# A change to a kernel

A Trainium2 kernel in raw Bass. Each change is traced through the code before it is run; then its result is given, and at the end why.

## The inputs

From the reference program:

~~~python
kernel_name = 'mk_xattn_seq_d4_seqx_r4_0c6d8c'
~~~

The reference program's inputs, by name, type and shape:

~~~text
x: float32 [2, 1024, 256]
ctx_1024: float32 [2, 77, 256]
mask_1xS2_bf0: bool [1, 77]
L0_xattn_norm1_scale: float32 [256]
L0_xattn_norm2_scale: float32 [256]
L0_xattn_Wq: float32 [256, 256]
L0_xattn_bq: float32 [256]
L0_xattn_Wk: float32 [256, 256]
L0_xattn_bk: float32 [256]
L0_xattn_Wv: float32 [256, 256]
L0_xattn_bv: float32 [256]
L0_xattn_Wz: float32 [256, 256]
L0_xattn_bz: float32 [256]
L0_xattn_Wgz: float32 [256, 256]
L0_xattn_bgz: float32 [256]
L0_xattn_Wgh: float32 [256, 256]
L0_xattn_bgh: float32 [256]
L0_xattn_Wg1: float32 [256, 64]
L0_xattn_bg1: float32 [64]
L0_xattn_Wg2: float32 [64, 256]
L0_xattn_bg2: float32 [256]
L0_xattn_Wgc1: float32 [256, 64]
L0_xattn_bgc1: float32 [64]
L0_xattn_Wgc2: float32 [64, 256]
L0_xattn_bgc2: float32 [256]
L0_xattn_Awq: float32 [256, 256]
L0_xattn_abq: float32 [256]
L0_xattn_Awk: float32 [256, 256]
L0_xattn_abk: float32 [256]
L0_xattn_Awv: float32 [256, 256]
L0_xattn_abv: float32 [256]
L0_xattn_Awo: float32 [256, 256]
L0_xattn_abo: float32 [256]
L0_xattn_Wf1: float32 [256, 1024]
L0_xattn_bf1: float32 [1024]
L0_xattn_Wf2: float32 [1024, 256]
L0_xattn_bf2: float32 [256]
L1_xattn_norm1_w: float32 [256]
L1_xattn_norm1_b: float32 [256]
L1_xattn_norm2_w: float32 [256]
L1_xattn_norm2_b: float32 [256]
L1_xattn_norm3_w: float32 [256]
L1_xattn_norm3_b: float32 [256]
L1_xattn_gamma1: float32 [256]
L1_xattn_gamma2: float32 [256]
L1_xattn_fc1_w: float32 [4, 256]
L1_xattn_fc1_b: float32 [4]
L1_xattn_fc2_w: float32 [256, 4]
L1_xattn_fc2_b: float32 [256]
L2_xattn_Wq: float32 [256, 256]
L2_xattn_bq: float32 [256]
L2_xattn_Wk: float32 [256, 256]
L2_xattn_bk: float32 [256]
L2_xattn_Wv: float32 [256, 256]
L2_xattn_bv: float32 [256]
L2_xattn_Wo: float32 [256, 256]
L2_xattn_ln_gamma: float32 [256]
L2_xattn_ln_beta: float32 [256]
L3_xattn_m_norm_w: float32 [256]
L3_xattn_in_proj_w: float32 [256, 1288]
L3_xattn_conv_w: float32 [768, 4]
L3_xattn_conv_b: float32 [768]
L3_xattn_dt_bias: float32 [8]
L3_xattn_A_log: float32 [8]
L3_xattn_D_skip: float32 [8]
L3_xattn_gnorm_w: float32 [512]
L3_xattn_out_proj_w: float32 [512, 256]
L3_xattn_ca_ln_w: float32 [256]
L3_xattn_ca_ln_b: float32 [256]
L3_xattn_Wq: float32 [256, 256]
L3_xattn_Wk: float32 [256, 256]
L3_xattn_Wv: float32 [256, 256]
L3_xattn_Wo: float32 [256, 256]
~~~

## The kernel

This version passes the check below. Parts that the changes do not touch are left out, as marked.

~~~python
from contextlib import ExitStack
import numpy as np
import concourse.bass as bass
from concourse import mybir
F32 = mybir.dt.float32
BF16 = mybir.dt.bfloat16
I32 = mybir.dt.int32
U8 = mybir.dt.uint8
ALU = mybir.AluOpType
ACT = mybir.ActivationFunctionType
AX = mybir.AxisListType
P = 128
B, S, D, M = 2, 1024, 256, 77
DC = D // P
T = 512
J = S // T
# ... lines 17 to 23 left out
SWEEPS_BF, SWEEPS_F = 2, 3
TOL = 2.0 ** -20
STEEP = 64.0
def layout():
    vec, at = {}, 0
# ... lines 29 to 35 left out
    mats = {}
# ... lines 37 to 40 left out
        mats[name] = (0, at0, at0 + n)
# ... lines 42 to 44 left out
        mats[name] = (1, at1, at1 + n)
# ... lines 46 to 48 left out
        mats[name] = (2, at2, at2 + n)
# ... lines 50 to 55 left out
def constants():
# ... lines 57 to 84 left out
    put("first", r < 12)
# ... lines 86 to 93 left out
def xattn_stack_kernel(nc, xT, ctxT, mask, maskc, vecs, m0, m1, m2, rows6, consts, outT):
    vcol, nvec, mats, sizes = layout()
    with ExitStack() as ctx:
# ... lines 97 to 99 left out
        SHARED = (
# ... lines 101 to 104 left out
            (("gam_mm", 8 * J), ("f2_mm", B * J), ("in_mm1", 10 * J)),
            (("hm", 8 * (SWEEPS_BF + SWEEPS_F + 1)), ("xt_mm0", 8)),
            (("pw", 3), ("hstart", 1), ("xt_mm1", 8)),
# ... lines 108 to 114 stand in the diff
            (("xr", B * J), ("dtr", 1), ("dm1", 8)),
            (("wf1", 2), ("wx0", 8)),
            (("ad", 4), ("iev0", 10 * J)),
# ... lines 118 to 133 left out
            (("d_ln", 2 * B), ("ef0", 2 * J)),
            (("d_r", 2 * B), ("ef1", 2 * J)),
            (("b1_ex", B * J), ("xs0", J)),
# ... lines 137 to 143 stand in the diff
            n = 0
            for name, comes in group:
                before[name], home[name] = n, "_".join(g[0] for g in group)
                n += comes
        STARTED = {"vector": ("opg", "x1", "x3", "y", "xh")}
# ... lines 149 to 154 left out
        def sem(name):
            name = home.get(name, name)
            if name not in sems:
                sems[name] = ctx.enter_context(nc.semaphore(name))
            return sems[name]
        def after(name, n):
            return sem(name), n + before.get(name, 0)
        X = sb("X", [P, DC, B, S])
# ... lines 163 to 165 left out
        WA = sb("WA", [P, sizes[0]])
        WB = sb("WB", [P, sizes[2]])
        KB = sb("KB", [P, B * S])
        VB = sb("VB", [P, B * 12 * P])
        KF = sb("KF", [P, 2, 2, B, M])
        VS = sb("VS", [M, 2, B, D])
# ... lines 172 to 176 left out
        AR = sb("AR", [P, ARENA])
        ps = ctx.enter_context(nc.psum_tensor("ps", [P, 8, 512], F32))
        def cn(name, rows=P):
            return CN[0:rows, CONST[name][0]:CONST[name][1]]
        def v(name, k=0):
            return VC[:, vcol[name][0] + k:vcol[name][0] + k + 1]
        def w(name, chunks):
            which, lo, hi = mats[name]
            return (WA, WA, WB)[which][:, lo:hi].rearrange("p (c n) -> p c n", c=chunks)
        class Carver:
            def __init__(self, at=0):
                self.at = at
            def take(self, *shape, parts=P):
                n = int(np.prod(shape))
                a = AR[0:parts, self.at:self.at + n]
                self.at += n
                assert self.at <= ARENA, self.at
                if len(shape) == 1:
                    return a
                names = "abcdef"[:len(shape)]
                pat = "p (" + " ".join(names) + ") -> p " + " ".join(names)
                return a.rearrange(pat, **{k: s for k, s in zip(names[:-1], shape[:-1])})
        c1 = Carver()
# ... lines 200 to 211 stand in the diff
            "p (c n) -> p c n", c=DC)
        def delta(q):
            at = (VB[:, 2 * DC * T:3 * DC * T], KB[:, DC * T:2 * DC * T])[q // B]
            return at[:, q % B * (DC * T // 2):(q % B + 1) * (DC * T // 2)].bitcast(BF16).rearrange("p (c t) -> p c t", c=DC)
# ... lines 216 to 222 stand in the diff
        assert h4 + DC * B * J * (T + 1) <= sizes[0]
        OKC = sb("OKC", [P, 4])
        AHEAD = ((0, 0), (0, 1), (1, 0))
        VX = [AAB[b] for b in range(B)]
# ... lines 227 to 230 left out
        UX = sb("UX", [P, 4, DC, B])
        c1b = Carver(sweeps_at)
        SQ = [c1b.take(DC, T) for _ in range(B)]
        RT = [c1b.take(T) for _ in range(B)]
        GG = [c1b.take(T) for _ in range(B)]
        UNITS = range(B * J)
        SQR1 = SQ + [c1b.take(DC, T) for _ in range(B)]
        RTR1 = RT + [OPG[:, 0, b, 0:T] for b in range(B)]
        c1c = Carver(DC * B * S)
        GB = [c1c.take(DC, T) for _ in range(B)]
        U0 = [c1c.take(DC * T // 2).bitcast(BF16).rearrange("p (c t) -> p c t", c=DC) for _ in range(B)]
        assert c1c.at <= lower
        c3 = Carver(lower)
        QS = [c3.take(DC, T) for _ in range(B)]
        PX = [c3.take(8 * T + 256) for _ in range(B)]
        PT = [a[:, 0:6 * T].rearrange("p (k t) -> p k t", k=6) for a in PX]
        ST = [c3.take(DC, T) for _ in range(B)]
        PF = [[a[:, 6 * T + k * ROWC * P:6 * T + (k + 1) * ROWC * P] for k in range(2)] for a in PX]
        PTX = [a[0:M, 0:8 * T].rearrange("m (s r t) -> m s r t", s=2, r=4) for a in PX]
# ... lines 250 to 257 stand in the diff
        NXS = KEPT[:, 0:DC * B * M].rearrange("p (c n) -> p c n", c=DC)
        ECA, ECB = (KEPT[:, DC * B * M + k * D:DC * B * M + (k + 1) * D] for k in range(2))
        G6, GS = (KEPT[:, DC * B * M + 2 * D + k * P:DC * B * M + 2 * D + (k + 1) * P] for k in range(2))
        NF = KEPT[0:M, DC * B * M + 2 * D + 2 * P:].rearrange("m (b n) -> m b n", b=B)
        c4 = Carver(DC * B * S)
# ... lines 263 to 271 left out
        assert c4.at <= lower
# ... lines 273 to 278 left out
        USR = c4r.take(B, S)
        YSR = c4r.take(B, S)
# ... lines 281 to 286 left out
        TILES = {0: ((0, 2, 0), (2, 3, 2), (3, 5, 0), (5, 6, 2), (6, 8, 0)),
# ... lines 288 to 300 left out
        XB = [a.rearrange("p (c n) -> p c n", c=XBC) for a in xb]
        CV = [c7.take(XBC, T) for _ in range(B)]
# ... lines 303 to 306 left out
        STATE = [c7.take(DI) for _ in range(B)]
# ... lines 308 to 319 left out
        SQA = [xb[b][:, 0:DC * T].rearrange("p (c t) -> p c t", c=DC) for b in range(B)]
# ... lines 321 to 326 left out
        XT, WX, SE, YT = ([xb[b][:, k:k + 512] for b in range(B)] for k in (1024, 1536, 2048, 2560))
        LAM, ETR, DTR, LR = (ef[0][:, k * T:(k + 1) * T] for k in range(4))
        WR, RR = (ef[1][:, k * T:(k + 1) * T] for k in range(2))
        WM, EEN = (VB[:, k * T:(k + 1) * T].rearrange("p (s n) -> p s n", s=SUB) for k in range(2))
        free = sizes[1]
        SQL = [WA[:, free + b * DC * T:free + (b + 1) * DC * T].rearrange("p (c t) -> p c t", c=DC) for b in range(B)]
        RTL = [WA[:, free + (B * DC + b) * T:free + (B * DC + b + 1) * T] for b in range(B)]
        assert free + (B * DC + B) * T <= sizes[0]
        XL = [KB[:, b * DC * T:(b + 1) * DC * T].rearrange("p (c t) -> p c t", c=DC) for b in range(B)]
# ... lines 336 to 350 left out
            def link(self, ins):
                self.n += 1
                ins.then_inc(self.sem, 1)
                self.eng.wait_ge(self.sem, self.j * self.PER + (self.base + self.n))
# ... lines 355 to 363 left out
        def mm(out, lhsT, rhs, first=True, last=True):
            return nc.tensor.matmul(out, lhsT, rhs, start=first, stop=last)
        def nk(j, per, k):
            return j * per + (k + 1)
        def n2(j, b):
            return nk(j, B, b)
        def tj(j):
            return bass.ds(j * T, T)
# ... lines 372 to 378 left out
        def bank(b, k):
            return ps[:, 4 * b + k, :]
# ... lines 381 to 386 left out
        BS = range(B)
# ... lines 388 to 391 left out
        CQ = w("WqT", 2)
# ... lines 393 to 453 left out
        def prep_act(act, p):
# ... lines 455 to 459 left out
            for k in range(2):
                half = slice(16 * k, 16 * k + 16)
                ins = nc.scalar.activation(VS[:, k, :, :].rearrange("m b (h n) -> m (b h) n", n=32)[:, :, half],
# ... lines 463 to 473 left out
                                            32 ** -0.5 if PARTS[p] == 1 else cn("half")[:, k:k + 1], ALU.add, ALU.mult).then_inc(sem("kv_kb"), 1)
# ... lines 475 to 511 left out
                    last = nc.tensor.transpose(bank(b, 0)[:, s * P:(s + 1) * P], MXP[b][:, s, :], cn("ident"))
# ... lines 513 to 560 left out
                    nc.scalar.activation(RTB[b], RTB[b], ACT.Exp, scale=-1.0).then_inc(sem("att_r"), 1)
# ... lines 562 to 575 left out
        def attn_dve(dve, p, j, meanwhile=None, first=None, then=None, begun=False):
            if not begun:
                maxima_dve(dve, p, j)
            if meanwhile:
                meanwhile()
            for g in range(DC):
                if first and g == 0:
                    first()
                for b in BS:
                    dve.wait_ge(*after("att_r", nchunk(p, j, g, b)))
                    nc.vector.tensor_tensor(ST[b][:, g, :], bank(b, 0), RTB[b], ALU.mult).then_inc(sem("att_ctx"), 1)
                if then and g == 0:
                    then()
# ... lines 589 to 637 left out
        def _(sp):
# ... lines 639 to 660 left out
        def _(pool):
# ... lines 662 to 705 left out
        def _(pe):
# ... lines 707 to 723 left out
                last = nc.tensor.transpose(ps[:, 6, c * P:(c + 1) * P], F6C[:, c * P:(c + 1) * P], cn("ident"))
# ... lines 725 to 727 left out
                last = nc.tensor.transpose(ps[:, 7, c * P:(c + 1) * P], E6[:, c * P:(c + 1) * P], cn("ident"))
# ... lines 729 to 736 left out
            for j in range(J):
                for b in BS:
# ... lines 739 to 742 left out
                    pe.wait_ge(*after("norm_xn", NORMS["r1"] + n2(j, b)))
# ... lines 744 to 753 left out
                    for t, to in ((FT6, 6), (ET6, 7)):
                        for c in range(DC):
                            last = mm(ps[:, to, 0:P], t[:, c, :], t[:, c, :], c == 0, c == DC - 1)
# ... lines 757 to 771 left out
                for b in BS:
                    for c in range(DC):
                        last = mm(bank(b, 1), CG[:, c, 0:P], XN[:, c, b, tj(j)], c == 0, c == DC - 1)
                    last.then_inc(sem("g_mm"), 1)
                for b in BS:
# ... lines 777 to 782 stand in the diff
                        last.then_inc(sem("zg_mm"), 1)
                for b in BS:
                    pe.wait_ge(*after("gg", n2(j, b)))
                    for k, (lo, mo, to) in enumerate(((0, 0, 3), (0, 1, 1), (64, 0, 0), (64, 1, 2))):
                        if k == 2:
                            pe.wait_ge(*after("zg", nk(j, 4, 2 * b + 1)))
# ... lines 789 to 795 stand in the diff
                    jj, b = q // B, q % B
                    pe.wait_ge(*after("h", nk(j, 8, 2 * q + 1)))
                    if hin is HB and jj:
# ... lines 799 to 806 stand in the diff
                for mo in range(DC):
                    for c in range(DC):
                        mm(ps[:, 3, T - 4 + mo:T - 3 + mo], feat(w("Awq", 2), c, mo), v("bq", c), c == 0, c == DC - 1)
                    for c in range(DC):
                        mm(ps[:, 3, T - 2 + mo:T - 1 + mo], feat(w("Awo", 2), c, mo), v("abv0", c), c == 0, c == DC - 1)
                pe.wait_ge(*after("nxs", 2))
# ... lines 813 to 816 left out
                keys_pe(pe, "a0", w("Awk", 2))
                values_pe(pe, "a0", w("Awv", 2))
# ... lines 819 to 822 left out
                pe.wait_ge(*after("kv_kb", KEYS["a0"] + 2))
                pe.wait_ge(*after("kv_vs", LAYER["a0"] + 1))
                pe.wait_ge(*after("nf", 1))
                pe.wait_ge(*after("cq", 1))
            for n in range(1, SWEEPS_BF):
# ... lines 828 to 835 stand in the diff
            def queries(j):
                lin_pe(pe, "q0_mm", j, CQ, lambda b, c: XN[:, c, b, tj(j)], (2 * j, 2 * j + 1))
# ... lines 838 to 845 left out
            def direct(b, mo):
                pe.wait_ge(*after("att_q", CHUNKS["a0"] + 2 * b + mo + 1))
                for c in range(DC):
                    last = mm(bank(b, mo), feat(w("Wv", 2), c, mo), XN[:, c, b, tj(0)], c == 0, c == DC - 1)
                last.then_inc(sem("vx_mm"), 1)
            pe.wait_ge(*after("g", 8 * (SWEEPS_BF + SWEEPS_F) + 4))
            queries(0)
            pe.wait_ge(*after("g", 8 * (SWEEPS_BF + SWEEPS_F + 1)))
# ... lines 854 to 860 left out
            pe.wait_ge(*after("kv_kb", KEYS["a0"] + 2))
            pe.wait_ge(*after("att_q", CHUNKS["a0"] + 2 * B))
# ... lines 863 to 869 left out
            with pe.If(need == 1):
                for jj in range(J):
                    with pe.Fori(0, T) as t:
                        pe.wait_ge(*after("xh", t + jj * (T + 1)))
# ... lines 874 to 878 left out
            pe.wait_ge(*after("kv_vs", LAYER["a0"] + 1))
            def attention0(j):
                attn_pe(pe, "a0", j, qs=(QS0, QS)[j], begun=j == 0)
                for b in BS:
                    pe.wait_ge(*after("att_ctx", nchunk("a0", j, 1, b)))
# ... lines 884 to 890 left out
            def scores1(q, at):
                b, span = part_of(q)
# ... lines 893 to 903 left out
                    last = nc.tensor.transpose(at[0:M, s * P:(s + 1) * P], PR[q % B][q // B][:, s, 0:M], cn("ident"))
# ... lines 905 to 1014 left out
                last = nc.tensor.transpose(ps[:, 1, s * P:(s + 1) * P], U6[:, s * P:(s + 1) * P], cn("ident"))
# ... lines 1016 to 1026 left out
            def maxima(i, to, times=1):
                for g in tuple(range(4)) * times:
                    t, half = 2 * i + g // 2, g % 2
# ... lines 1030 to 1041 left out
                    last = nc.tensor.transpose(ps[:, to + t // 4, (t % 4) * P:(t % 4 + 1) * P], MX4[:, t, :], cn("ident"))
                last.then_inc(sem("mr_mm"), 1)
            def weights(n, m, read):
                b, half = n // 2, n % 2
                first, past, to = TILES[n][m]
# ... lines 1047 to 1231 left out
                        last = nc.tensor.transpose(ps[:, 6, k * P:(k + 1) * P], LR[:, k * P:(k + 1) * P], cn("ident"))
# ... lines 1233 to 1235 left out
                        last = nc.tensor.transpose(ps[:, 5, k * P:(k + 1) * P], WR[:, k * P:(k + 1) * P], cn("ident"))
                    last.then_inc(sem("rows_mm"), 1)
                    pe.wait_ge(sem("ltm"), 1)
                    mm(ps[:, 7, :], cn("last"), RN[0]).then_inc(sem("een_mm"), 1)
# ... lines 1240 to 1287 left out
                        last = nc.tensor.transpose(bank(b, 0)[:, c * P:(c + 1) * P], CV[b][:, c, sub], cn("ident"))
                    last.then_inc(sem(of("xt_mm", b)), 1)
                    nc.tensor.transpose(bank(b, 1)[:, 0:P], CV[b][:, 4, sub], cn("ident"))
# ... lines 1291 to 1365 left out
        def _(act):
            act.wait_ge(*after("ld_cn", 16))
            act.wait_ge(*after("ld_vec", 16))
            def squares1(q):
                b, span = part_of(q)
# ... lines 1371 to 1380 left out
            act.wait_ge(*after("cn_xc", 1))
# ... lines 1382 to 1397 left out
            for j in range(J):
                for b in BS:
                    for mo in range(DC):
                        act.wait_ge(*after("z_mm", nk(j, 4, 2 * b + mo)))
                        nc.scalar.activation(Z[:, mo, b, tj(j)], bank(b, 2 + mo), ACT.Identity, bias=v("bz", mo)).then_inc(sem("z"), 1)
                act.wait_ge(*after("wready", 1))
                for b in BS:
                    act.wait_ge(*after("g_mm", n2(j, b)))
                    nc.scalar.activation(GG[b], bank(b, 1), ACT.Gelu_apprx_tanh, bias=cb("gcb")).then_inc(sem("gg"), 1)
                for b in BS:
                    act.wait_ge(*after("z", nk(j, 4, 2 * b + 1)))
                    nc.scalar.activation(Z16[:, :, b, tj(j)], Z[:, :, b, tj(j)], ACT.Copy).then_inc(sem("z16"), 1)
                if j:
                    for b in BS:
                        act.wait_ge(*after("gclip", b + 1))
                        nc.scalar.activation(OPG[:, :, b, tj(0)], GB[b], ACT.Identity, bias=cn("ones")[:, 0:1]).then_inc(sem("opg"), 1)
                    act.wait_ge(*after("opg", B))
                act.wait_ge(*after("h", 8 + j * 4))
                for b in BS:
                    for mo in range(DC):
                        act.wait_ge(*after("zg", nk(j, 4, 2 * b + mo)))
                        nc.scalar.activation(U0[b][:, mo, :], ZG[:, mo, b, tj(j)], ACT.Sigmoid).then_inc(sem("g"), 1)
                for b in BS:
                    for k, (dst, bias, to) in enumerate(((GB[b][:, 0], v("bg2", 0), 3), (GB[b][:, 1], v("bg2", 1), 1),
                                                         (SQ[b][:, 0], v("bgc2", 0), 0), (SQ[b][:, 1], v("bgc2", 1), 2))):
                        act.wait_ge(*after("gam_mm", nk(j, 8, 4 * b + k)))
                        nc.scalar.activation(dst, bank(b, to), ACT.Sigmoid, bias=bias).then_inc(sem("gam"), 1)
            for b in BS:
                act.wait_ge(*after("o16", n2(1, b)))
                nc.scalar.activation(GB[b], GB[b], ACT.Relu, bias=CLIP[:, 0:1]).then_inc(sem("clip"), 1)
                act.wait_ge(*after("clip", 2 * b + 1))
# ... lines 1429 to 1440 stand in the diff
            def memory():
                prep_act(act, "a0")
                act.wait_ge(*after("cq_mm", 1))
                for k in range(DC):
                    ins = nc.scalar.activation(CQ[:, k, :], ps[:, 7, k * D:(k + 1) * D], ACT.Copy, scale=v("n1", k))
# ... lines 1446 to 1458 stand in the diff
                nc.scalar.activation(CHANGE[q], CHANGE[q], ACT.Sigmoid, bias=cn("steep"), scale=-STEEP / (4.0 * TOL),
                                     accum_out=OKC[:, q:q + 1]).then_inc(sem("okc"), 1)
# ... lines 1461 to 1467 left out
            for n, (b, mo) in enumerate(AHEAD):
                act.wait_ge(*after("vx_mm", n + 1))
                act.wait_ge(*after("h", 8 * (SWEEPS_BF + SWEEPS_F + 1) + 6 + 2 * b))
                nc.scalar.activation(VX[b][:, mo, :], bank(b, mo), ACT.Copy).then_inc(sem("vx"), 1)
# ... lines 1472 to 1477 left out
            with act.If(need == 1):
                with act.Fori(0, S) as t:
                    act.wait_ge(*after("xu", t + 1))
                    nc.scalar.activation(UX[:, 0], UX[:, 0], ACT.Sigmoid).then_inc(sem("xg"), 1)
            act.wait_ge(*after("decided", 1))
            def queries(b):
                for mo in range(DC):
                    act.wait_ge(*after("q0_mm", nk(1, 4, 2 * b + mo)))
                    nc.scalar.activation(QS[b][:, mo, :], bank(b, 2 + mo), ACT.Identity, bias=cb("CQb", mo)).then_inc(sem("att_q"), 1)
            def squares(j, b):
                act.wait_ge(*after("xr", n2(j, b)))
                nc.scalar.activation(ST[b], xs(b, j), ACT.Square).then_inc(sem("norm_sq"), 1)
# ... lines 1490 to 1494 left out
            def weighted(q):
                b, span = part_of(q)
                act.wait_ge(*after("norm_xn", NORMS["l1"] + q + 1))
                for c in range(DC):
                    nc.scalar.activation(X[:, c, b, span], XC1[q][:, c, :], ACT.Identity, bias=v("l1b2", c), scale=v("l1w2", c)).then_inc(sem("f"), 1)
# ... lines 1500 to 1538 left out
            for q in UNITS[B:]:
                b, span = part_of(q)
# ... lines 1541 to 1561 left out
            for q in UNITS[:B]:
                b, span = part_of(q)
                act.wait_ge(*after("rep_mm", q + 1))
                nc.scalar.activation(USR[:, b, span], ps[:, q, :], ACT.Copy).then_inc(sem("us"), 1)
            for q in UNITS[B:]:
                b, span = part_of(q)
# ... lines 1568 to 1570 left out
            def weights(n, m):
                first, past, to = TILES[n][m]
# ... lines 1573 to 1617 left out
            for piece, b, j, s in mamba_order():
# ... lines 1619 to 1671 left out
                    nc.scalar.activation(AE[j], ps[:, 3, :], ACT.Identity, bias=cn("first"), scale=cn("later")).then_inc(sem("ab"), 1)
# ... lines 1673 to 1692 left out
                elif piece == "s1":
                    def decay(b):
                        act.wait_ge(*after(of("s7", b), n))
                        for h in range(HM):
                            head = slice(h * PD, (h + 1) * PD)
                            col = 32 * (B * j + b) + h
                            ins = nc.scalar.activation(SE[b][:, head], STATE[b][:, head], ACT.Copy, scale=EEN[:, s, col:col + 1])
# ... lines 1700 to 1740 left out
        def _(dve):
            begin(dve, "vector")
            ch = Chain(dve, "dve_step")
            TT, TS, STT = nc.vector.tensor_tensor, nc.vector.tensor_scalar, nc.vector.scalar_tensor_tensor
            dve.wait_ge(*after("ld_vec", 16))
            dve.wait_ge(*after("ld_cn", 16))
            nc.vector.memset(NF, 0.0).then_inc(sem("nfz"), 1)
            dve.wait_ge(*after("ld_cx", 16))
            dve.wait_ge(*after("cn_mean", 1))
            TT(CXC, CX[:, :, :], bc(ps[:, 4, 0:B * M], DC, 1), ALU.subtract).then_inc(sem("cn_xc"), 1)
# ... lines 1751 to 1753 left out
            def normed1(q):
                b, span = part_of(q)
                dve.wait_ge(*after("norm_rt", NORMS["r1"] + q + 1))
                TT(XN[:, :, b, span], X[:, :, b, span], bc(RTR1[q], DC, 1), ALU.mult).then_inc(sem("norm_xn"), 1)
# ... lines 1758 to 1763 left out
            TS(F6C, R6[:, 0, :], TOT6[:, 1:2], None, ALU.subtract).then_inc(sem("f6"), 1)
            dve.wait_ge(*after("f6", 1))
            ch.link(TT(E6, F6C, R6[:, 1, :], ALU.mult))
            TT(E6, E6, R6[:, 2, :], ALU.add).then_inc(sem("e6"), 1)
# ... lines 1768 to 1771 left out
            for k in range(2):
                TS(w("Wz", 2)[:, k, :], w("Wz", 2)[:, k, :], v("n1", k), None, ALU.mult).then_inc(sem("wz"), 1)
# ... lines 1774 to 1776 left out
            dve.wait_ge(*after("e6", 1))
# ... lines 1778 to 1783 left out
            for k in range(2):
                TS(CG[:, k, 0:P], ps[:, 1, k * P:(k + 1) * P], v("n1", k), None, ALU.mult)
            ch.link(TT(cb("gcb"), ps[:, 1, 2 * P:2 * P + 1], v("bg1c"), ALU.add))
# ... lines 1787 to 1792 stand in the diff
                TS(CXC[:, c, :], CXC[:, c, :], v("l1w1", c), v("l1b1", c), ALU.mult, ALU.add).then_inc(sem("nx"), 1)
            dve.wait_ge(*after("nx", DC))
            for c in range(DC):
                TS(NXS[:, c, :], CXC[:, c, :], D ** -0.5, None, ALU.mult).then_inc(sem("nxs"), 1)
            TT(cb("zgb"), v("bgz", 0), v("bgh", 0), ALU.add)
            TT(cb("zgb", 1), v("bgz", 1), v("bgh", 1), ALU.add)
            for k in range(2):
# ... lines 1800 to 1806 stand in the diff
                    for mo in range(DC):
                        dve.wait_ge(*after("zg_mm", nk(j, 4, 2 * b + mo)))
                        TS(ZG[:, mo, b, tj(j)], bank(b, 2 * mo), cb("zgb", mo), None, ALU.add).then_inc(sem("zg"), 1)
                for b in BS:
                    dve.wait_ge(*after("gam", nk(j, 8, 4 * b + 3)))
                    ch.link(TT(GB[b], GB[b], SQ[b], ALU.mult))
# ... lines 1813 to 1828 stand in the diff
                prep_dve(dve, "a0", "abk0")
                dve.wait_ge(*after("nf_mm", 1))
                TT(CB[:, 0:2], ps[:, 3, T - 4:T - 2], VC[:, vcol["abq"][0]:vcol["abq"][1]], ALU.add)
                ch.link(TT(CB[:, 5:7], ps[:, 3, T - 2:T], CB[:, 5:7], ALU.add))
                TS(NF[:, :, 0:4], ps[0:M, 2, T - 16:T].rearrange("p (b n) -> p b n", b=B)[:, :, 0:4], D ** 0.5, None, ALU.mult).then_inc(sem("nf"), 1)
            def difference(q):
# ... lines 1835 to 1841 stand in the diff
                    if q >= 1:
                        jj, b = (q - 1) // B, (q - 1) % B
                        span = slice(1, T + 1)
                        dve.wait_ge(*after("hm", nk(j, 8, 2 * q - 1)))
                        if jj == 1:
# ... lines 1847 to 1866 stand in the diff
            sweep(SWEEPS_BF + SWEEPS_F, H, last=True)
            difference(2 * B - 1)
            dve.wait_ge(*after("mz", 1))
            def counted():
                dve.wait_ge(*after("count", 1))
                ch.link(nc.vector.tensor_reduce(TOT[:, 0:1], ps[0:1, 1, T - 8:T - 4], AX.X, ALU.add))
                ch.link(nc.vector.tensor_scalar(TOT[:, 1:2], TOT[:, 0:1], float(D * B * S) - 0.5, None, ALU.is_ge))
                nc.vector.tensor_scalar(FLAG[:, 0:1], TOT[:, 1:2], -1.0, 1.0, ALU.mult, ALU.add).then_inc(sem("flag"), 1)
            maxima_dve(dve, "a0", 0, counted)
            dve.wait_ge(*after("flag", 1))
            need = dve.value_load(FLAG[0:1, 0:1], min_val=0, max_val=1)
            with dve.If(need == 1):
                cx = Chain(dve, "exact_step")
                for jj in range(J):
                    if jj:
                        nc.vector.tensor_copy(H[:, :, :, jj, 0:1], H[:, :, :, jj - 1, T:T + 1]).then_inc(sem("xh"), 1)
                        dve.wait_ge(*after("xh", jj * (T + 1)))
                    with dve.Fori(0, T) as t:
                        cx.enter(t)
                        at, now = bass.ds(t, 1), bass.ds(t + jj * T, 1)
# ... lines 1887 to 1896 stand in the diff
            dve.sem_inc(sem("decided"), 1)
            def added0(j):
                for b in BS:
                    for mo in range(DC):
                        xd = X[:, mo, b, tj(j)]
                        dve.wait_ge(*after("xr_mm", nk(j, 4, 2 * b + mo)))
                        ch.link(STT(out=xd, in0=bank(b, mo), scalar=cb("xob", mo), in1=xd, op0=ALU.add, op1=ALU.add))
                        ins = TT(xd, xd, H[:, mo, b, j, 1:T + 1], ALU.add)
                    ins.then_inc(sem("xr"), 1)
                for b in BS:
                    dve.wait_ge(*after("norm_sq", NORMS["r2"] + n2(j, b)))
                    TT(ST[b][:, 0], ST[b][:, 0], ST[b][:, 1], ALU.add).then_inc(sem("norm_sqs"), 1)
            def normed0(j):
                if j == 0:
                    dve.wait_ge(*after("wf1", 2))
                for b in BS:
                    dve.wait_ge(*after("norm_rt", NORMS["r2"] + n2(j, b)))
                    TT(XCM[j][b], xs(b, j), bc(RTB[b], DC, 1), ALU.mult).then_inc(sem("norm_xn"), 1)
            def mlp_added(j):
                for b in BS:
                    dve.wait_ge(*after("f2_mm", n2(j, b)))
                    for mo in range(DC):
                        xd = X[:, mo, b, tj(j)]
                        ins = STT(out=xd, in0=bank(b, 2 + mo), scalar=v("bf2", mo), in1=xd, op0=ALU.add, op1=ALU.add)
                    ins.then_inc(sem("x1"), 1)
            def weighted1(q):
                b, span = part_of(q)
                dve.wait_ge(*after("norm_xn", NORMS["l1"] + q + 1))
                TS(X[:, 1, b, span], XC1[q][:, 1, :], v("l1w2", 1), v("l1b2", 1), ALU.mult, ALU.add).then_inc(sem("fd"), 1)
            def context1(units, at, between=None, then=None):
                dve.wait_ge(*after("x1", units[-1] + 1))
                norm_dve(dve, "l1", 0, lambda q: X[:, :, part_of(q)[0], part_of(q)[1]], RT1, lambda q: XC1[q], True, XC1, SQ1, units, at("mean"), between, then)
                for q in units:
# ... lines 1930 to 1932 left out
                    ch.link(nc.vector.tensor_reduce(MX[:, b, k, 0:4], sc, AX.X, ALU.max, negate=True))
                    TT(PR[b][k][:, 0:4, 0:M], sc, bc(MX[:, b, k, 0:4], M, 2), ALU.add).then_inc(sem("b1_sh"), 1)
                for q in units:
                    dve.wait_ge(*after("b1_ex", q + 1))
# ... lines 1937 to 1942 stand in the diff
                        dve.wait_ge(*after("vx", n + 1))
# ... lines 1944 to 1950 stand in the diff
            normed0(1)
            mlp_added(0)
            context1(UNITS[:B], lambda item: lambda q, k: bank(q, MLP[1].index(item) % 2))
# ... lines 1954 to 1957 left out
            TS(NEG3[:, :].rearrange("p (h m) -> p h m", h=4), bc(KEEP[:, :], 4, 1), cn("neg"), None, ALU.mult)
            ch.link(nc.vector.tensor_copy(ONESB[:, :], cn("ones")))
            TS(KEEP[:, :], KEEP[:, :], -1.0, 1.0, ALU.mult, ALU.add)
            dve.wait_ge(*after("h4", 1))
            TS(U5, U5, cn("row")[:, 0:1], None, ALU.add).then_inc(sem("u5"), 1)
            dve.wait_ge(*after("wu_mm", 1))
            dve.wait_ge(*after("u5", 1))
            TT(WU, ps[:, 3, :], U5, ALU.mult).then_inc(sem("wu"), 1)
# ... lines 1966 to 1969 left out
            TS(cb("negm")[0:M], MKC[0:M, :].bitcast(U8)[:, 0:1], -1e9, None, ALU.mult)
            ET_A = cb("A")
            dve.wait_ge(*after("expa", 1))
            ch.link(TS(ET_A, ET_A, -1.0, None, ALU.mult))
            dve.wait_ge(*after("v_r", 1))
            ch.link(TT(U6, U5, VR, ALU.mult))
            TS(U6, U6, cn("row")[:, 1:2], None, ALU.add).then_inc(sem("u6"), 1)
            dve.wait_ge(*after("ld_w3", 16))
            for c in range(DC):
                TS(w("Wdt", 2)[:, c, :], w("Wdt", 2)[:, c, :], v("mnw", c), None, ALU.mult)
                ins = TS(w("Win", 2)[:, c, :], w("Win", 2)[:, c, :], v("mnw", c), None, ALU.mult)
            ch.link(ins)
            dve.sem_inc(sem("w3ready"), 1)
            for q in UNITS[B:]:
                b, span = part_of(q)
                dve.wait_ge(*after("rep_mm", q + 1))
                nc.vector.tensor_copy(USR[:, b, span], ps[:, q, :]).then_inc(sem("us"), 1)
            for q in UNITS[:B]:
                b, span = part_of(q)
                dve.wait_ge(*after("rep_mm", B * J + q + 1))
                TS(YSR[:, b, span], ps[:, 4 + q, :], cn("row")[:, 2:3], None, ALU.add).then_inc(sem("ys"), 1)
# ... lines 1991 to 1996 left out
            def maxima1(t):
                at = 4 + 2 * (t % 2)
                dve.wait_ge(*after("p1", t + 5))
                nc.vector.tensor_reduce(MN[:, 1, t:t + 1], ps[:, at:at + 2, :].rearrange("p k n -> p (k n)"), AX.X, ALU.max, negate=True).then_inc(sem("mn"), 1)
# ... lines 2001 to 2017 left out
            def added(n):
                b, half = n // 2, n % 2
# ... lines 2020 to 2064 left out
            def first_normed():
# ... lines 2066 to 2070 left out
                for b in BS:
                    ins = TT(SQA[b], X[:, :, b, 0:T], X[:, :, b, 0:T], ALU.mult)
# ... lines 2073 to 2075 left out
            for c in range(DC):
                ins = TS(w("Wq3", 2)[:, c, :], w("Wq3", 2)[:, c, :], v("caw", c), None, ALU.mult)
# ... lines 2078 to 2098 left out
            def conv(b, j, first):
# ... lines 2100 to 2102 left out
                for tap in range(TAPS - 1):
                    for k in (first, first + 1):
                        ins = STT(out=CV[b][:, k, :], in0=XB[b][:, k, tap:tap + T], scalar=v("convw", 4 * k + tap), in1=CV[b][:, k, :],
# ... lines 2106 to 2118 left out
            def squares3():
                for u in BS:
                    ins = TT(SQL[u], XL[u], XL[u], ALU.mult)
# ... lines 2122 to 2130 left out
            for piece, b, j, s in mamba_order():
# ... lines 2132 to 2156 left out
                elif piece == "dt":
# ... lines 2158 to 2165 left out
                    for k in range(SUB):
                        at = slice(k * P, (k + 1) * P)
                        ins = nc.vector.tensor_tensor_scan(LR[:, at], cn("ones"), LAM[:, at], 0.0, ALU.mult, ALU.add)
# ... lines 2169 to 2194 left out
                elif piece == "s3":
# ... lines 2196 to 2198 left out
                    for c in range(4):
                        yc = YT[b][:, c * P:(c + 1) * P]
                        ins = STT(out=yc, in0=CV[b][:, c, sub], scalar=v("dskip", c), in1=yc, op0=ALU.mult, op1=ALU.add)
                    ch.link(ins)
                    TT(ZF[b][:, :, sub], c3d(YT[b]), ZF[b][:, :, sub], ALU.mult).then_inc(sem(of("y7", b)), 1)
                elif piece == "out":
# ... lines 2205 to 2209 left out
                    for mo in range(DC):
# ... lines 2211 to 2213 left out
                        ins = TT(xd, t, xd, ALU.add)
                    ins.then_inc(sem(of("x4", b)), 1)
            def output3(j):
                for b in BS:
                    for mo in range(DC):
                        xd = X[:, mo, b, tj(j)]
                        dve.wait_ge(*after("y_mm3", nk(j, 4, 2 * b + mo)))
                        ins = TT(xd, bank(b, mo), xd, ALU.add)
# ... lines 2222 to 2233 left out
def kernel(**inputs):
# ... lines 2235 to 2238 left out
    vcol, nvec, mats, sizes = layout()
# ... lines 2240 to 2268 left out
        which, lo, hi = mats[name]
# ... lines 2270 to 2306 left out
~~~

## The check

Each version is built for the chip and then run in the instruction-level simulator with its race detector on. The run must end, and the outputs must be finite and agree with the reference within bounds. A version can fail by a data race, a semaphore race, a deadlock, NaN or inf, wrong values, a read of memory that it has not written, or a refusal by the build. The simulator fills memory that was never written with NaN and refuses most reads of bytes that still belong to an earlier tile.

## Change 1, to the kernel above

~~~diff
--- before.py
+++ after.py
@@ -108,7 +108,7 @@
             (("gg", B * J), ("bt0", 8)),
             (("gam", 8 * J), ("ff", 16 * J), ("bt1", 8)),
             (("g", 8 * (SWEEPS_BF + SWEEPS_F + 1)), ("dme0", 8)),
-            (("z", 4 * J), ("dme1", 8)),
+            (("z", 4 * J), ("summed", 4 * SWEEPS_F), ("dme1", 8)),
             (("zg", 4 * J), ("ldt", 1), ("dtx0", 8)),
             (("okc", 4), ("dtx1", 8)),
             (("dd", 4), ("dm0", 8)),
@@ -137,7 +137,7 @@
             (("b1_pt", B * J), ("xs1", J)),
             (("cn_mean", 1), ("s_mm", 2), ("cn_ms", 1), ("g6_mm", 2), ("nf_mm", 1), ("h4_mm", 1), ("wu_mm", 1), ("var_mm", 1), ("ut_mm", 1), ("se0", 7)),
             (("cn_sq", 1), ("ft6", 2), ("cn_ln", 1), ("cn_rt", 1), ("h4", 1), ("v_ln", 1), ("v_r", 1), ("ut", 1), ("se1", 7)),
-            (("nfz", 1), ("cn_xc", 1), ("f6", 1), ("e6", 1), ("nx", DC), ("nxs", DC), ("u5", 1), ("wu", 1), ("u6", 1), ("ab", J)),
+            (("nfz", 1), ("cn_xc", 1), ("f6", 1), ("e6", 1), ("wgz", 1), ("nx", DC), ("nxs", DC), ("u5", 1), ("wu", 1), ("u6", 1), ("ab", J)),
         )
         before, home = {}, {}
         for group in SHARED:
@@ -200,12 +200,16 @@
         XN = c1.take(DC, B, S)
         H = c1.take(DC, B, J, T + 1)
         lower = c1.at
-        Z = c1.take(DC, B, S)
         ZG = c1.take(DC, B, S)
         OPG = c1.take(DC, B, S)
         sweeps_at = c1.at
-        UGB, GZB, AAB = ([c1.take(DC, T) for _ in range(B)] for _ in range(3))
-        UG, GZ, AA = ([[a[:, mo, :] for mo in range(DC)] for a in both] for both in (UGB, GZB, AAB))
+        UGB, AAB = ([c1.take(DC, T) for _ in range(B)] for _ in range(2))
+        UG = [[a[:, mo, :] for mo in range(DC)] for a in UGB]
+        late = c1.take(DC * B * T)
+        z_at = c1.at
+        Z = c1.take(DC, B, S)
+        early = WA[:, mats["WkT"][1]:mats["Wgh"][1]]
+        C = [a.rearrange("p (c b t) -> p c b t", c=DC, b=B) for a in (early, late)]
         HB = VB[:, 0:DC * B * J * (T + 2) // 2].bitcast(BF16).rearrange(
             "p (c b j s) -> p c b j s", c=DC, b=B, j=J)
         WGB = KB[:, 0:DC * D // 2].bitcast(BF16).rearrange(
@@ -216,7 +220,8 @@
         DH = [delta(q) for q in range(2 * B)]
         def narrow(a):
             return a[:, 0, :].bitcast(BF16).rearrange("p (c t) -> p c t", c=DC)
-        UG16, GZ16, AA16 = ([narrow(a) for a in both] for both in (UGB, GZB, AAB))
+        UG16, AA16 = ([narrow(a) for a in both] for both in (UGB, AAB))
+        C16 = [a.bitcast(BF16).rearrange("p (c b t) -> p c b t", c=DC, b=B) for a in (KB[:, DC * T:2 * DC * T], late[:, 0:DC * T])]
         Z16, O16 = (WA[:, mats[name][1]:mats[name][2]].bitcast(BF16).rearrange("p (c b s) -> p c b s", c=DC, b=B) for name in ("Wf1", "Wf2"))
         h4 = mats["Wz"][1]
         H4 = WA[:, h4:h4 + DC * B * J * (T + 1)].rearrange("p (c b j s) -> p c b j s", c=DC, b=B, j=J)
@@ -250,8 +255,10 @@
         MXP = [VB[:, b * 1024:b * 1024 + T].rearrange("p (s n) -> p s n", s=SUB) for b in range(B)]
         MXT = [VB[:, b * 1024 + T:b * 1024 + 2 * T] for b in range(B)]
         PR = [[PF[b][k][:, 0:SLOTS * M].rearrange("p (h m) -> p h m", h=SLOTS) for k in range(2)] for b in range(B)]
+        RTB = [c3.take(T) for _ in range(B)]
+        assert c3.at <= z_at
+        c3.at = z_at
         XC = [c3.take(DC, T) for _ in range(B)]
-        RTB = [c3.take(T) for _ in range(B)]
         XCM = [XC, [c3.take(DC, T) for _ in range(B)]]
         FH = [[QS[b][:, k, :] if k < 2 else PT[b][:, k - 2, :] for k in range(8)] for b in range(B)]
         KEPT = sb("KEPT", [P, DC * B * M + 2 * D + 2 * P + B * 32])
@@ -777,6 +784,7 @@
                     pe.wait_ge(*after("z", nk(j, 4, 2 * b + 1)))
                     if not j:
                         pe.wait_ge(*after("norm_ln", NORMS["r1"] + B * J))
+                        pe.wait_ge(*after("wgz", 1))
                     for mo in range(DC):
                         for c in range(DC):
                             last = mm(bank(b, 2 * mo), feat(w("Wgz", 2), c, mo), Z[:, c, b, tj(j)], c == 0, c == DC - 1)
@@ -789,7 +797,7 @@
                         mm(bank(b, to), WA[lo:lo + 64, mats["Wg2c"][1] + mo * P:mats["Wg2c"][1] + (mo + 1) * P], GG[b][lo:lo + 64, :]).then_inc(sem("gam_mm"), 1)
             pe.sem_inc(sem("hm"), 8)
             pe.wait_ge(*after("gam", 8 * J))
-            def sweep(j, hin, wgt, between=None):
+            def sweep(j, hin, wgt, between=None, inputs=range(DC)):
                 for q in range(2 * B):
                     if q == B and between:
                         between()
@@ -799,8 +807,9 @@
                         pe.wait_ge(*after("hstart", 1))
                     for mo in range(DC):
                         for c in range(DC):
-                            last = mm(bank(b, 2 * jj + mo), wgt[:, c, mo * P:(mo + 1) * P], hin[:, c, b, jj, 0:T], c == 0, False)
-                        last = mm(bank(b, 2 * jj + mo), cn("ident"), ZG[:, mo, b, jj * T:(jj + 1) * T], False, True)
+                            last = mm(bank(b, 2 * jj + mo), wgt[:, c, mo * P:(mo + 1) * P], hin[:, c, b, jj, 0:T], c == 0, mo not in inputs and c == DC - 1)
+                        if mo in inputs:
+                            last = mm(bank(b, 2 * jj + mo), cn("ident"), ZG[:, mo, b, jj * T:(jj + 1) * T], False, True)
                         last.then_inc(sem("hm"), 1)
             def memory():
                 pe.wait_ge(*after("ld_kv0", 16))
@@ -828,8 +837,8 @@
                 sweep(n, HB, WGB, memory if n == 1 else None)
             sweep(SWEEPS_BF, HB, WGB)
             with pe.Fori(0, SWEEPS_F - 1) as j:
-                sweep(j + (SWEEPS_BF + 1), H, w("Wgh", 2))
-            sweep(SWEEPS_BF + SWEEPS_F, H4, w("Wgh", 2))
+                sweep(j + (SWEEPS_BF + 1), H, w("Wgh", 2), None, (0,))
+            sweep(SWEEPS_BF + SWEEPS_F, H4, w("Wgh", 2), None, (0,))
             def counted():
                 pe.wait_ge(*after("okc", 2 * B))
                 mm(ps[0:1, 1, T - 8:T - 4], cn("ones")[:, 0:1], OKC[:, :]).then_inc(sem("count"), 1)
@@ -1429,12 +1438,16 @@
                 nc.scalar.activation(GB[b], GB[b], ACT.Relu, bias=CLIP[:, 1:2], scale=-1.0).then_inc(sem("clip"), 1)
                 act.wait_ge(*after("clip", 2 * b + 2))
                 nc.scalar.activation(OPG[:, :, b, tj(1)], GB[b], ACT.Identity, bias=CLIP[:, 2:3], scale=-1.0).then_inc(sem("opg"), 1)
-            def gates(j, to=UG, between=None):
+            def gates(j, to=UG, between=None, sums=None):
                 for q in range(2 * B):
                     if between and q == B:
                         between()
                     jj, b = q // B, q % B
                     for mo in range(DC):
+                        if sums is not None and mo:
+                            act.wait_ge(*after("summed", nk(sums, 4, q)))
+                            nc.scalar.activation(to[b][mo], to[b][mo], ACT.Sigmoid).then_inc(sem("g"), 1)
+                            continue
                         act.wait_ge(*after("hm", nk(j, 8, 2 * q + mo)))
                         act.wait_ge(*after("h", nk(j, 8, 4 + 2 * q + mo)))
                         nc.scalar.activation(to[b][mo], bank(b, 2 * jj + mo), ACT.Sigmoid).then_inc(sem("g"), 1)
@@ -1446,13 +1459,17 @@
                 ins.then_inc(sem("cq"), 1)
             for n in range(1, SWEEPS_BF):
                 gates(n, [[a[:, mo, :] for mo in range(DC)] for a in UG16], memory)
-            with act.Fori(0, SWEEPS_F + 1) as j:
-                gates(j + SWEEPS_BF)
-            CHANGE = (UGB[0], GZB[0], UGB[1], GZB[1])
+            gates(SWEEPS_BF)
+            with act.Fori(0, SWEEPS_F) as j:
+                gates(j + (SWEEPS_BF + 1), sums=j)
+            spent = WA[:, mats["Awk"][1]:mats["Awv"][2]].rearrange("p (c t) -> p c t", c=DC)
+            CHANGE = (UGB[0], spent, UGB[1], spent)
             def moved(q):
                 act.wait_ge(*after("dh_mm", q + 1))
                 at = 4 * (q % B) + 2
                 act.wait_ge(*after("h", 8 * (SWEEPS_BF + SWEEPS_F + 1) + (8 if q >= B else 6)))
+                if q > B:
+                    act.wait_ge(*after("okc", B))
                 nc.scalar.activation(CHANGE[q], ps[:, at:at + 2, :], ACT.Abs).then_inc(sem("ad"), 1)
             def tested(q):
                 act.wait_ge(*after("ad", q + 1))
@@ -1787,6 +1804,7 @@
             dve.sem_inc(sem("wready"), 1)
             for q in UNITS[B:]:
                 normed1(q)
+            TT(w("Wgz", 2), w("Wgz", 2), w("Wgh", 2), ALU.add).then_inc(sem("wgz"), 1)
             dve.wait_ge(*after("cn_rt", 1))
             ch.link(TT(CXC, CXC, bc(CRT, DC, 1), ALU.mult))
             for c in range(DC):
@@ -1800,7 +1818,6 @@
                 STT(out=cb("xob", k), in0=v("bv", k), scalar=0.1, in1=v("abo", k), op0=ALU.mult, op1=ALU.add)
                 ins = nc.vector.tensor_copy(WGB[:, k, :], w("Wgh", 2)[:, k, :])
             ch.link(ins)
-            ch.link(nc.vector.memset(HB[:, :, :, 0, 0:1], 0.0))
             dve.sem_inc(sem("h"), 8)
             for j in range(J):
                 for b in BS:
@@ -1813,16 +1830,22 @@
                     TS(O16[:, :, b, tj(j)], GB[b], 1.0, None, ALU.add).then_inc(sem("o16"), 1)
                 for b in BS:
                     dve.wait_ge(*after("o16", n2(j, b)))
+                    dve.wait_ge(*after("z16", n2(j, b)))
+                    ch.link(TT(C16[j][:, :, b, :], O16[:, :, b, tj(j)], Z16[:, :, b, tj(j)], ALU.mult))
+                    TT(C16[j][:, :, b, 0:T - 1], C16[j][:, :, b, 0:T - 1], Z16[:, :, b, j * T + 1:(j + 1) * T], ALU.subtract)
+                    if j:
+                        TT(HB[:, :, b, 0, T:T + 1], HB[:, :, b, 0, T:T + 1], Z16[:, :, b, T:T + 1], ALU.subtract)
+                    else:
+                        TS(HB[:, :, b, 0, 0:1], Z16[:, :, b, 0:1], -1.0, None, ALU.mult)
                     dve.wait_ge(*after("g", nk(j, 4, 2 * b + 1)))
-                    dve.wait_ge(*after("z16", n2(j, b)))
-                    ch.link(TT(AA16[b], U0[b], Z16[:, :, b, tj(j)], ALU.mult))
                     ch.link(TT(U0[b], O16[:, :, b, tj(j)], U0[b], ALU.subtract))
                     for mo in range(DC):
-                        nc.vector.tensor_tensor_scan(HB[:, mo, b, bass.ds(j, 1), 1:T + 1].rearrange("p a n -> p (a n)"), U0[b][:, mo, :], AA16[b][:, mo, :],
+                        nc.vector.tensor_tensor_scan(HB[:, mo, b, bass.ds(j, 1), 1:T + 1].rearrange("p a n -> p (a n)"), U0[b][:, mo, :], C16[j][:, mo, b, :],
                                                      HB[:, mo, b, 0, bass.ds(j * T, 1)], ALU.mult, ALU.add).then_inc(sem("h"), 1)
                 for b in BS if j == 0 else ():
                     TS(GB[b], GB[b], LO, HI, ALU.max, ALU.min).then_inc(sem("gclip"), 1)
             dve.wait_ge(*after("h", 16))
+            TT(C16[0][:, :, :, T - 1:T], C16[0][:, :, :, T - 1:T], Z16[:, :, :, T:T + 1], ALU.subtract)
             ch.link(nc.vector.tensor_copy(HB[:, :, :, 1, 0:1], HB[:, :, :, 0, T:T + 1]))
             dve.sem_inc(sem("hstart"), 1)
             def memory():
@@ -1835,7 +1858,16 @@
                 dve.wait_ge(*after("h", 8 * (SWEEPS_BF + SWEEPS_F + 1) + DC * (q + 1)))
                 now, then = (a[:, :, q % B, q // B, 1:T + 1] for a in (H, H4))
                 TT(DH[q], now, then, ALU.subtract).then_inc(sem("dd"), 1)
-            def sweep(j, dst, gate=lambda q: UGB[q % B], opg=OPG, z=Z, aa=AAB, gz=GZB, between=None, last=False):
+            def drive(j):
+                for b in BS:
+                    ch.link(TT(C[j][:, :, b, :], OPG[:, :, b, tj(j)], Z[:, :, b, tj(j)], ALU.mult))
+                    past = T if j + 1 < J else T - 1
+                    ch.link(TT(C[j][:, :, b, 0:past], C[j][:, :, b, 0:past], Z[:, :, b, j * T + 1:j * T + 1 + past], ALU.subtract))
+            def summed(j, q):
+                jj, b = q // B, q % B
+                dve.wait_ge(*after("hm", nk(j, 8, 2 * q + 1)))
+                TT(UGB[b][:, 1, :], bank(b, 2 * jj + 1), ZG[:, 1, b, tj(jj)], ALU.add).then_inc(sem("summed"), 1)
+            def sweep(j, dst, gate=lambda q: UGB[q % B], opg=OPG, drives=C, aa=AAB, between=None, last=False):
                 for q in range(2 * B + 1):
                     if q == 2 and between:
                         between()
@@ -1847,20 +1879,24 @@
                             nc.vector.tensor_copy(dst[:, :, b, 1, 0:1], dst[:, :, b, 0, T:T + 1])
                         half = slice(jj * T, (jj + 1) * T)
                         dve.wait_ge(*after("g", nk(j, 8, 2 * q - 1)))
-                        TT(aa[b], opg[:, :, b, half], gate(q - 1), ALU.subtract)
-                        ch.link(TT(gz[b], gate(q - 1), z[:, :, b, half], ALU.mult))
+                        ch.link(TT(aa[b], opg[:, :, b, half], gate(q - 1), ALU.subtract))
+                        if j > SWEEPS_BF and q < 2 * B:
+                            summed(j, q)
+                        elif j >= SWEEPS_BF and q == 2 * B and not last:
+                            summed(j + 1, 0)
                         for mo in range(DC):
                             first = dst[:, mo, b, 0, T * jj:T * jj + 1]
-                            nc.vector.tensor_tensor_scan(dst[:, mo, b, jj, span], aa[b][:, mo, :], gz[b][:, mo, :],
+                            nc.vector.tensor_tensor_scan(dst[:, mo, b, jj, span], aa[b][:, mo, :], drives[jj][:, mo, b, :],
                                                          first, ALU.mult, ALU.add).then_inc(sem("h"), 1)
                         if last and q >= 2:
                             difference(q - 2)
             for n in range(1, SWEEPS_BF):
-                sweep(n, HB, lambda q: UG16[q % B], O16, Z16, AA16, GZ16, memory)
+                sweep(n, HB, lambda q: UG16[q % B], O16, C16, AA16, memory)
             dve.wait_ge(*after("opg", B * J))
-            ch.link(nc.vector.memset(H[:, :, :, 0, 0:1], 0.0))
-            sweep(SWEEPS_BF, H)
-            ch.link(nc.vector.memset(H4[:, :, :, 0, 0:1], 0.0))
+            drive(0)
+            ch.link(TS(H[:, :, :, 0, 0:1], Z[:, :, :, 0:1], -1.0, None, ALU.mult))
+            sweep(SWEEPS_BF, H, between=lambda: drive(1))
+            ch.link(TS(H4[:, :, :, 0, 0:1], Z[:, :, :, 0:1], -1.0, None, ALU.mult))
             for n in range(1, SWEEPS_F - 1):
                 sweep(SWEEPS_BF + n, H)
             sweep(SWEEPS_BF + SWEEPS_F - 1, H4)
@@ -1887,10 +1923,9 @@
                         dve.wait_ge(*after("xm", t + (jj * T + 1)))
                         TT(UX[:, 0], ps[:, 7, 0:2 * B].rearrange("p (c b) -> p c b", c=DC), ZG[:, :, :, now].rearrange("p c b s -> p c (b s)"), ALU.add).then_inc(sem("xu"), 1)
                         dve.wait_ge(*after("xg", t + (jj * T + 1)))
-                        TT(UX[:, 1], UX[:, 0], Z[:, :, :, now].rearrange("p c b s -> p c (b s)"), ALU.mult)
                         cx.link(TT(UX[:, 2], OPG[:, :, :, now].rearrange("p c b s -> p c (b s)"), UX[:, 0], ALU.subtract))
                         cx.link(TT(UX[:, 3], UX[:, 2], H[:, :, :, jj, at].rearrange("p c b s -> p c (b s)"), ALU.mult))
-                        TT(H[:, :, :, jj, bass.ds(t + 1, 1)].rearrange("p c b s -> p c (b s)"), UX[:, 3], UX[:, 1], ALU.add).then_inc(sem("xh"), 1)
+                        TT(H[:, :, :, jj, bass.ds(t + 1, 1)].rearrange("p c b s -> p c (b s)"), UX[:, 3], C[jj][:, :, :, at].rearrange("p c b s -> p c (b s)"), ALU.add).then_inc(sem("xh"), 1)
                         cx.turn()
                     cx.leave(T)
                     dve.wait_ge(*after("xh", jj * (T + 1) + T))
@@ -1937,6 +1972,10 @@
                     b, k = q % B, q // B
                     ch.link(nc.vector.tensor_reduce(RS[:, b, k, 0:4], PR[b][k][:, 0:4, 0:M], AX.X, ALU.add))
                     nc.vector.reciprocal(RS[:, b, k, 0:4], RS[:, b, k, 0:4]).then_inc(sem("b1_ri"), 1)
+            def shifted():
+                for b in BS:
+                    ins = TT(X[:, :, b, 0:S - 1], X[:, :, b, 0:S - 1], Z[:, :, b, 1:S], ALU.add)
+                ch.link(ins)
             def ahead_added(*at):
                 if at in ((), (0, 1)):
                     for n, (b, mo) in enumerate(AHEAD):
@@ -1944,7 +1983,7 @@
                         xd = X[:, mo, b, tj(0)]
                         ins = TT(xd, xd, VX[b][:, mo, :], ALU.add)
                     ch.link(ins)
-            attn_dve(dve, "a0", 0, begun=True, then=ahead_added)
+            attn_dve(dve, "a0", 0, begun=True, first=shifted, then=ahead_added)
             added0(0)
             attn_dve(dve, "a0", 1, lambda: normed0(0))
             added0(1)
~~~

### Trace

**Step 1. The hunks.**
- Semaphores: `summed` (12) goes between `z` and `dme1`; `wgz` (1) goes before `nx`.
- Arena: `Z` moves from `lower` to the end, `GZB` goes, `late` appears, and `AAB` and `UGB` move. `C` is `early` (in WA) plus `late`.
- `C16` sits in KB and `late`; `GZ16` goes.
- `RTB` is taken before `XC`; `XC` and `XCM` start at `z_at`.
- PE: waits for `wgz`; the float sweeps add ZG only for mo 0.
- ACT: `gates` reads summed UGB for mo 1; `CHANGE` uses `spent`; `moved` gains an okc wait.
- DVE: Wgz += Wgh, shifted state start, drives, `summed`, scans on `drives`.
- Exact path uses C. `shifted` adds Z into X as `first` of attention 0.

**Step 2. Is the algebra right?** The old recurrence is h_t = (o−g)h_{t−1} + g z_t. With k_t = h_t − z_{t+1} it becomes k_t = (o−g)k_{t−1} + o z_t − z_{t+1}, starting at −z_0. The gate becomes Wgh k + (Wgz+Wgh) z. `drive` uses past = T for j=0 and T−1 for j=1, so the last column has nothing subtracted. `shifted` restores X[0:S−1] with Z[1:S]. It agrees.

**Step 3. First bf16 pass.** At j=0 column T−1 of C16[0] lacks z_T, so HB[0,T] holds h. At j=1, `TT(HB[..., T:T+1], ..., Z16[..., T:T+1])` corrects it before the scan reads it at j*T. C16[0][T−1] is corrected after `h` 16. The linked `TT(U0...)` stands between these writes and the scan. Consistent.

**Step 4. Does `summed` deadlock?** The float sweeps are j = 3, 4, 5, four units each: 12 increments. `summed(3,0)` is issued in sweep 2 at q=4 and waits for hm 3·8+2 = 26. PE reaches 8+8+8+2 = 26 once h ≥ 26, and sweep 2 unit 0 gives that (8+8+8+2). In a middle trip, `summed(4,2)` waits hm 38. PE there needs h 38, which sweep 3 unit 2 has given. Last is `summed(5,3)`, hm 48, needing h 48, complete after sweep 4. ACT waits 4·sums+q+1, 1 to 12. No cycle.

**Step 5. Shared semaphore.** `z` gives 8, `summed` then runs 9 to 20, `dme1` starts at 20. All z waits precede gates and hm, so no summed increment can meet a z wait.

**Step 6. UGB reuse.** `summed(j,q)` writes UGB[b][:,1] after the subtraction for unit q−1, which is now linked. Unit q−2, the last user of that b, is earlier still. ACT's in-place sigmoid waits for `summed`. PSUM bank 4b+2jj+1 is read by DVE before g, hence before the h that PE waits for. Closed.

**Step 7. `spent`.** q=1 and q=3 share it, and q=3 waits okc 2. Whether `tested(1)` is issued before `moved(3)` lies in omitted lines, as does what the WA ranges of `early` and `spent` hold.

**Step 8. Arena addresses, in floats.** XN takes 4096 and H 2·2·2·513 = 4104, so `lower` = 8200.
Before: Z 8200, ZG 12296, OPG 16392, `sweeps_at` 20488, UGB 20488, GZB 22536, AAB 24584 to 26632.
After: ZG 8200, OPG 12296, `sweeps_at` 16392, UGB 16392–18440, AAB 18440–20488, late 20488–22536, Z 22536–26632.
From 8200, c3 gives QS to 10248, PX[0] to 14600, PX[1] to 18952, ST[0] 18952–19976, ST[1] to 21000, RTB to 22024. `assert c3.at <= z_at` holds (22024 ≤ 22536). XC 22536–24584 and XCM's second part to 26632 lie over Z.

**Step 9. Does XC hit Z too soon?** `normed0(0)` writes XC in attention 1, and `shifted` reads Z in attention 0, linked, on the same engine. This one holds.

**Step 10. Who still lives in AAB after the sweeps?** `VX = [AAB[b] for b in range(B)]`. ACT writes VX[0][:,0], VX[0][:,1] and VX[1][:,0] for AHEAD, and DVE reads them in `ahead_added`. Their places are now:
- VX[0][:,0]: 18440–18952, inside PX[1].
- VX[0][:,1]: 18952–19464, exactly ST[0][:,0,:].
- VX[1][:,0]: 19464–19976, exactly ST[0][:,1,:].

Before the change VX was at 24584 and up, while ST ended at 21000. XC and XCM lay above ST, but `normed0` had not yet run.

**Step 11. Does the reader come before the overwriter?** The call is `attn_dve(dve, "a0", 0, begun=True, first=shifted, then=ahead_added)`. At g=0 it runs `first()`, then for b=0 `TT(ST[b][:, g, :], bank(b, 0), RTB[b], ALU.mult).then_inc(sem("att_ctx"), 1)`, then b=1, then `then()`. `ahead_added()` has at == (), so it proceeds: it waits `vx` and adds VX[0][:,0], then VX[0][:,1]. That second read takes bytes that DVE's own ST[0][:,0] write has just replaced with attention context. DVE does not wait for att_ctx here. The waits between are att_r and vx, both raised by ACT, and no `ch.link` falls between the ST writes and this read. The Trainium skill's VectorE page says that the DRAIN does not make a same-engine read-after-write safe without a semaphore. It is an unordered read-after-write, and even in order the value would be wrong.

**Step 12. Other side of the overlap.** VX[0][:,0] lies under the end of PX[1], where PF[1][1] and PTX[1] reach. Most of the lines that fill those are omitted, so no order is claimed there.

**Step 13. Legality.** `summed` has one PSUM input and one SBUF input; the other new operations read SBUF only. Nothing there is refused.

**Step 14. Weighing.** The VX/ST overlap is met on every schedule in attention 0 and does not depend on the exact path. Taken first, it should be reported as a data race on DVE's unlinked write and read of 18952–19464. Wrong values would follow if same-queue order were accepted. The okc order in omitted lines is a lesser doubt.

Verdict before the run: it fails with a data race (chance of passing: 4 in 100).

### Result

The version failed with a data race.

~~~text
RaceCondition: Single-core race (core 0)
READ(AR) without proper synchronization with prior op WRITE(AR) which is DVE instruction #196, but this READ is only synchronized with DVE instructions through #195.
Prior Instruction I-4841 : DVE TensorTensor wait:S[att_r]>=1 out=[dt.float32@AR_set+18952:[[26640, 128], [1, 512]]] in=[dt.float32@ps_set:[[4096, 128], [1, 512]], dt.float32@AR_set+21000:[[26640, 128], [1, 512]]] op=AluOpType.mult  update:S[att_ctx]++1
Current Instruction I-4847 : DVE TensorTensor wait:S[vx]>=2 out=[dt.float32@X_set+2048:[[4096, 128], [1, 512]]] in=[dt.float32@X_set+2048:[[4096, 128], [1, 512]], dt.float32@AR_set+18952:[[26640, 128], [1, 512]]] op=AluOpType.add 
~~~

## Trying a fix

Step 11 found it: I-4841 writes `ST[0][:, 0, :]` at AR 18952, and I-4847, after `vx` 2, reads `VX[0][:, 1, :]` there. Step 10's other two overlaps, with `PX[1]` and `ST[0][:, 1, :]`, are to be cured too: `VX` is to avoid everything written before `ahead_added`.

~~~diff
--- before.py
+++ after.py
@@ -204,7 +204,8 @@
         OPG = c1.take(DC, B, S)
         sweeps_at = c1.at
-        UGB, AAB = ([c1.take(DC, T) for _ in range(B)] for _ in range(2))
+        UGB = [c1.take(DC, T) for _ in range(B)]
         UG = [[a[:, mo, :] for mo in range(DC)] for a in UGB]
         late = c1.take(DC * B * T)
+        AAB = [c1.take(DC, T) for _ in range(B)]
         z_at = c1.at
         Z = c1.take(DC, B, S)
@@ -250,5 +251,5 @@
         PX = [c3.take(8 * T + 256) for _ in range(B)]
         PT = [a[:, 0:6 * T].rearrange("p (k t) -> p k t", k=6) for a in PX]
-        ST = [c3.take(DC, T) for _ in range(B)]
+        RTB = [c3.take(T) for _ in range(B)]
         PF = [[a[:, 6 * T + k * ROWC * P:6 * T + (k + 1) * ROWC * P] for k in range(2)] for a in PX]
         PTX = [a[0:M, 0:8 * T].rearrange("m (s r t) -> m s r t", s=2, r=4) for a in PX]
@@ -256,8 +257,8 @@
         MXT = [VB[:, b * 1024 + T:b * 1024 + 2 * T] for b in range(B)]
         PR = [[PF[b][k][:, 0:SLOTS * M].rearrange("p (h m) -> p h m", h=SLOTS) for k in range(2)] for b in range(B)]
-        RTB = [c3.take(T) for _ in range(B)]
+        XC = [c3.take(DC, T) for _ in range(B)]
         assert c3.at <= z_at
         c3.at = z_at
-        XC = [c3.take(DC, T) for _ in range(B)]
+        ST = [c3.take(DC, T) for _ in range(B)]
         XCM = [XC, [c3.take(DC, T) for _ in range(B)]]
         FH = [[QS[b][:, k, :] if k < 2 else PT[b][:, k - 2, :] for k in range(8)] for b in range(B)]
~~~

`AAB` becomes 20488–22536, `RTB` 18952–19976, `XC` 19976–22024 and `ST` 22536–24584. The used `VX` chunks lie under `XC` alone, first written by `normed0(0)` after the linked `ahead_added`. `ST` overwrites `Z` only after the linked `shifted`. The assertion still has 512 floats of room, and `XCM[1]` keeps its place. Left-out later overlays, and the omitted contents of `early` and `spent`, remain the main risk. Chance of passing: 76 in 100.

The patched version passed the check.

The run confirms that the re-carved arena clears the simulator's check; the patched version was not run on a chip. The patch cures the fault by giving `VX` bytes of its own until `ahead_added` has read them. All of the change's arithmetic stays. `ST` over `Z` now leans on `shifted` running before the first `ST` write. The address moves were not tested one by one, and printed output does not show that `need == 1` was taken. That path reads `C[1]` in `late`, 18440–20488, which now lies under `RTB`, the end of `PX[1]` and the start of `XC`; most of the lines that fill those are left out. The try asked too much in at least one place: `ahead_added` reads `VX[1][:, 0]` at `g == 0` and is linked, and in the printed lines `ST[0][:, 1, :]` is first written at `g == 1`, so that overlap needed no cure.

## Why change 1 failed

The deciding rule is the checker's: for VectorE instructions such as these two, a same-engine read after a write must be ordered by an explicit drain or by a wait after that write, through its own increment or that of a later compute instruction of the engine. The Trainium skill's VectorE page names a semaphore as a remedy for such a read, but it also reports that one intervening DVE op removed the staleness, and such ops stand here. A chip would still be harmed (not run), because one buffer holds two live values, so a mere wait would add attention context. Before the change `VX` lay above `ST`; of the buffers that `c3` carves as printed, its used chunks shared bytes only with the second part of `XCM`, which `normed0(1)` writes later.

The trace in hindsight. Steps 10 and 11 decided it, and step 14 named the right fault. The numbers of steps 8 and 10 recount correctly.

Step 3 is false in one place: "The linked `TT(U0...)` stands between these writes and the scan". That holds for the `HB` correction. The `C16[0]` correction comes after both first-pass scans, its reader is sweep 1, and the linked `tensor_copy` into `HB` stands between.

Steps 7 and 12 stopped at left-out lines. The patched version keeps `spent` and its okc wait, so that doubt is settled as far as the simulator's run goes. The overlap of `VX[0][:, 0]` with `PX[1]` is absent there, since `AAB` starts at 20488 and `PX[1]` ends at 18952.

To carry over. When an arena is re-carved, list every alias of each moved buffer (here `VX` on `AAB`) and compare its new range with the buffers of the later phase in which the alias is still live, including accesses on one engine with no wait between them.
